# A change to a kernel

A Trainium2 kernel in raw Bass. Each change is traced through the code before it is run; then its result is given, and at the end why.

## The inputs

From the reference program:

~~~python
kernel_name = 'mk_xattn_ffn_d2_seqx_r4_27e445'
~~~

The reference program's inputs, by name, type and shape:

~~~text
x: float32 [4, 512, 256]
ctx_1024: float32 [4, 1601, 256]
mask_Bx1xSxS2_ik1: int32 [4, 1, 512, 1601]
L0_xattn_Wq: float32 [256, 256]
L0_xattn_bq: float32 [256]
L0_xattn_Wk: float32 [256, 256]
L0_xattn_bk: float32 [256]
L0_xattn_Wv: float32 [256, 256]
L0_xattn_bv: float32 [256]
L0_ffn_w_q: float32 [256, 512]
L0_ffn_w_k: float32 [256, 512]
L0_ffn_w_gate: float32 [256, 64]
L0_ffn_value_experts: float32 [8, 8, 256, 64]
L0_ffn_output_experts: float32 [8, 8, 64, 256]
L1_xattn_wq_w: float32 [256, 256]
L1_xattn_wq_b: float32 [256]
L1_xattn_wk_w: float32 [256, 256]
L1_xattn_wk_b: float32 [256]
L1_xattn_wv_w: float32 [256, 256]
L1_xattn_wv_b: float32 [256]
L1_xattn_fo_w: float32 [256, 256]
L1_xattn_fo_b: float32 [256]
L1_ffn_gate_weight: float32 [32, 256]
L1_ffn_gate_up_proj: float32 [32, 384, 256]
L1_ffn_down_proj: float32 [32, 256, 192]
~~~

## The kernel

This version passes the check below. Parts that the changes do not touch are left out, as marked.

~~~python
from contextlib import ExitStack, contextmanager
import numpy as np
import concourse.bass as bass
from concourse import mybir
ALU = mybir.AluOpType
ACT = mybir.ActivationFunctionType
AX_X = mybir.AxisListType.X
F32 = mybir.dt.float32
BF16 = mybir.dt.bfloat16
I32 = mybir.dt.int32
P = 128
NB, S, D = 4, 512, 256
SK = 1601
NT = S // P
NC = D // P
NKT = -(-SK // P)
# ... lines 17 to 25 left out
HC, DC = 16, 16
SCALE_C = float(D) ** -0.5
NG, GH = 4, 4
NS = 3
VW = 32
TERMS = [(0, 0), (0, 1), (0, 2), (1, 0), (1, 1), (2, 0)]
KROWS = len(TERMS) * DC
MASKED = -1e20
# ... lines 34 to 40 stand in the diff
        self.nc, self.ctx = nc, ctx
        self.sems = []
    def sb(self, ctx, name, shape, dt=F32):
        return ctx.enter_context(self.nc.sbuf_tensor(name, shape, dt))
    def sem(self, name):
        s = self.ctx.enter_context(self.nc.semaphore(name))
        self.sems.append(s)
        return s
    @contextmanager
    def semaphores(self):
        self.sems = []
        with ExitStack() as self.ctx:
# ... lines 53 to 66 left out
def norm_vector(v, k, n, x, xn):
    for t in range(NT):
        v.bn_stats(k.stats[:, t, :], x[:, t, :]).then_inc(n.stats, 1)
    for t in range(NT):
        v.wait_ge(n.stats, t + 1)
        v.bn_aggr(k.mv[:, t, :], k.stats[:, t, :]).then_inc(n.aggr, 1)
    v.wait_ge(n.std, 1)
    v.reciprocal(k.rstd[:, :], k.std[:, :]).then_inc(n.rstd, 1)
    v.wait_ge(n.rstd, 1)
    for t in range(NT):
        v.tensor_scalar(xn[:, t, :], x[:, t, :], k.mv[:, t, 0:1], k.rstd[:, t:t + 1],
                        ALU.subtract, ALU.mult).then_inc(n.normed, 1)
def norm_scalar(act, k, n):
    act.wait_ge(n.aggr, NT)
    k.nc.scalar.activation(k.std[:, :], k.mv[:, :, 1], ACT.Sqrt, bias=k.eps[:, 0:1]).then_inc(n.std, 1)
def norm_tensor(pe, k, n, xn):
    for t in range(NT):
        pe.wait_ge(n.normed, t + 1)
        for c in range(NC):
            mm = pe.transpose(k.ps[:, c, t * P:(t + 1) * P], xn[:, t, c * P:(c + 1) * P], k.ident[:, :])
    mm.then_inc(n.turned, 1)
def turned_scalar(act, k, n, xT):
    act.wait_ge(n.turned, 1)
    k.nc.scalar.copy(xT[:, 0, :], k.ps[:, 0, :]).then_inc(n.xT_a, 1)
def turned_vector(v, k, n, xT):
    v.wait_ge(n.turned, 1)
    v.tensor_copy(xT[:, 1, :], k.ps[:, 1, :]).then_inc(n.xT_v, 1)
def turned_wait(eng, n):
    eng.wait_ge(n.xT_a, 1)
    eng.wait_ge(n.xT_v, 1)
def setup(k, A):
# ... lines 98 to 108 stand in the diff
            g.memset(k.sel[:, :, :], 0.0).then_inc(ones_done, 1)
            g.memset(k.onesb[:, :], 1.0).then_inc(ones_done, 1)
            g.memset(k.before[:, :], 0.0).then_inc(ones_done, 1)
            g.wait_ge(ones_done, 6)
            g.affine_select(out=k.before[:, :], in_=k.before[:, :], compare_op=ALU.is_ge, fill=1.0, base=0,
                            pattern=[[-1, P]], channel_multiplier=1).then_inc(sel_done, 1)
            for m in (k.ident, k.identb):
                g.affine_select(out=m[:, :], in_=m[:, :], compare_op=ALU.not_equal, fill=1.0, base=0,
                                pattern=[[-1, P]], channel_multiplier=1).then_inc(sel_done, 1)
            g.affine_select(out=k.causal[:, :], in_=k.causal[:, :], compare_op=ALU.is_ge, fill=MASKED, base=0,
                            pattern=[[-1, P]], channel_multiplier=1).then_inc(sel_done, 1)
            for part in range(3):
                g.wait_ge(sel_done, 4 + part)
                v = k.sel[:, :, :].rearrange("p j (a i) -> p j a i", a=2)
                g.affine_select(out=v, in_=v, compare_op=ALU.not_equal, fill=1.0, base=-EB * part,
# ... lines 124 to 129 stand in the diff
            v.memset(k.gp[:, :, :], 0.0).then_inc(eps_done, 1)
            for i in range(KD):
                v.memset(k.number[:, i:i + 1], float(i + 1)).then_inc(eps_done, 1)
# ... lines 133 to 150 stand in the diff
    n = NormSems(k, "na")
    (ld_x, ld_ctxT, ld_ctx, q_mm, q_ev, qk_mm, qk_ev, kb_mm, kb_ev, s_mm, top, top2, bias, exped, turned,
     pt_v, pt_a, pv_mm, o_ev, f_mm, f_ev, rsum, xb_done) = (
        k.sem("a_" + x) for x in (
            "ld_x", "ld_ctxT", "ld_ctx", "q_mm", "q_ev", "qk_mm", "qk_ev", "kb_mm", "kb_ev", "s_mm", "top", "top2",
            "bias", "exp", "turned", "pt_v", "pt_a", "pv_mm", "o_ev", "f_mm", "f_ev", "rsum", "xb"))
    with ExitStack() as own:
        ctxN = k.sb(own, "ctxN", [P, NKT, D])
        qT = k.sb(own, "a_qT", [P, NC, S])
        qk = k.sb(own, "a_qk", [P, NC, S])
# ... lines 161 to 168 left out
        block = own.enter_context(nc.Block())
        @block.sync
        def _(sp):
            sp.dma_start(k.x[:, :, :], A["x"][bass.ds(b, 1)].rearrange("a (t p) d -> p (a t) d", p=P)).then_inc(ld_x, 16)
            sp.dma_start(ctxT[:, :, :], A["ctxT"][bass.ds(b, 1)].rearrange("a (c p) s -> p (a c) s", p=P)).then_inc(ld_ctxT, 16)
            sp.dma_start(ctxN[:, 0:NKT - 1, :], A["ctx"][bass.ds(b, 1), 0:P * (NKT - 1)].rearrange(
                "a (t p) d -> p (a t) d", p=P)).then_inc(ld_ctx, 16)
            sp.dma_start(ctxN[0:KW[-1], NKT - 1, :], A["ctx"][bass.ds(b, 1), P * (NKT - 1):SK].rearrange(
                "a p d -> p (a d)")).then_inc(ld_ctx, 16)
            for c in range(NC):
                sp.dma_start(k.vxB[:, c], A["B_vx"][c * P:(c + 1) * P].rearrange("p h n -> p h n")).then_inc(k.ld_vx, 16)
            for a in range(2):
                for h in range(0, HB, 4):
                    sp.dma_start(k.oxB[a * DB:(a + 1) * DB, h:h + 4], A["B_ox"][h:h + 4, :, a].rearrange(
                        "h j p n -> p h j n")).then_inc(k.ld_ox, 16)
        @block.gpsimd
        def _(g):
# ... lines 186 to 191 stand in the diff
            turned_wait(pe, n)
            for m in range(NC):
                for c in range(NC):
                    mm = pe.matmul(ps[:, 2 + m, :], k.wqA[:, c, m * P:(m + 1) * P], k.xT[:, c, :],
                                   start=c == 0, stop=c == NC - 1)
                mm.then_inc(q_mm, 1)
            pe.wait_ge(q_ev, NC)
            for m in range(NC):
# ... lines 200 to 261 left out
        def _(act):
            norm_scalar(act, k, n)
            turned_scalar(act, k, n, k.xT)
            for m in range(NC):
                act.wait_ge(q_mm, m + 1)
                nc.scalar.activation(qT[:, m, :], ps[:, 2 + m, :], ACT.Identity,
                                     bias=k.bqA[:, m:m + 1]).then_inc(q_ev, 1)
            for i in range(NT + 1):
                if i < NT:
                    act.wait_ge(bias, i + 1)
                    if i >= 2:
                        act.wait_ge(turned, NKC * (i - 1))
                    nc.scalar.activation(prob[:, i % 2, :], ps[:, 0:4, :].rearrange("p a n -> p (a n)")[:, 0:SK],
                                         ACT.Exp, bias=mx[:, 2, i:i + 1], scale=SCALE_A,
# ... lines 276 to 287 left out
        def _(v):
            v.wait_ge(ld_x, 16)
            norm_vector(v, k, n, k.x, k.xn)
# ... lines 291 to 305 left out
            for i in range(NT + 2):
                if i < NT:
# ... lines 308 to 313 left out
                    v.tensor_scalar(mx[:, 2, i:i + 1], mx[:, 1, i:i + 1], kb[:, i:i + 1], -SCALE_A, ALU.subtract,
                                    ALU.mult).then_inc(bias, 1)
# ... lines 316 to 323 left out
def attention_b(k, A, b):
# ... lines 325 to 337 left out
    with ExitStack() as own:
        qz = k.sb(own, "b_qz", [P, HB, S])
        kT = k.sb(own, "b_kT", [P, HB // 2, S])
# ... lines 341 to 350 left out
        oT = k.sb(own, "b_oT", [P, S])
        gr = k.sb(own, "b_gr", [P, 2, NT, EB])
        gT = k.sb(own, "b_gT", [P, S], BF16)
        og = k.sb(own, "b_og", [P, 2, NJ, S])
        gp = k.gp
        block = own.enter_context(nc.Block())
        @block.gpsimd
        def _(g):
            g.memset(qz[:, :, :], 0.0).then_inc(zero_q, 1)
            for u in range(HB * NT):
                h, t = u // NT, u % NT
                g.wait_ge(val_sum, u + 1)
                g.tensor_copy(val[:, t, h, 1, :], val[:, t, h, 0, :]).then_inc(val_two, 1)
        @block.tensor
        def _(pe):
            norm_tensor(pe, k, n, k.xn)
# ... lines 367 to 427 left out
            def values(h):
                pe.wait_ge(ev_a, 2 * h + 2)
                pe.wait_ge(ev_v, 6 * h + 1)
                pe.wait_ge(val_two, NT * (h + 1))
                if h >= 1:
                    pe.wait_ge(o_ev, h)
                for i in range(NT):
                    mm = pe.matmul(ps[:, 5, i * P:S],
                                   val[:, i, h, :, :].rearrange("p a d -> p (a d)"),
                                   pT[:, OFF[i]:OFF[i] + S - i * P], start=i == 0, stop=i == NT - 1)
                mm.then_inc(pv_mm, 1)
# ... lines 439 to 450 left out
            for h in range(HB):
# ... lines 452 to 454 left out
                values(h)
# ... lines 456 to 460 left out
        def _(act):
# ... lines 462 to 471 left out
            def probabilities(h):
                for o, t in enumerate(ORDER):
# ... lines 474 to 477 left out
                    nc.scalar.activation(prob[:, h % 2, POFF[t]:POFF[t] + (t + 1) * P],
                                         ps[:, bank, off:off + (t + 1) * P], ACT.Exp, bias=mx[:, h, t:t + 1],
# ... lines 480 to 495 left out
        def _(v):
            norm_vector(v, k, n, k.x, k.xn)
# ... lines 498 to 532 left out
            def maxima(h):
                for o, t in enumerate(ORDER):
                    v.wait_ge(s_mm, NT * h + DONE[o])
                    bank, off = SC[t]
                    v.tensor_reduce(mx[:, h, t:t + 1], ps[:, bank, off:off + (t + 1) * P], AX_X, ALU.max,
                                    negate=True).then_inc(top, 1)
# ... lines 539 to 556 left out
            maxima(0)
            for h in range(HB):
# ... lines 559 to 561 left out
                if h + 1 < HB:
                    maxima(h + 1)
# ... lines 564 to 584 left out
def context_c(k, A, b):
    nc, ps = k.nc, k.ps
    ld_ctxT = [k.sem(f"x_ld_ctxT{i}") for i in range(2)]
    (k_mm, k_ev, v_mm, v_ev, split_k, stored) = (
        k.sem("x_" + x) for x in ("k_mm", "k_ev", "v_mm", "v_ev", "split_k", "stored"))
    with ExitStack() as own:
# ... lines 591 to 595 left out
        block = own.enter_context(nc.Block())
        @block.sync
        def _(sp):
            for r in range(2):
                sp.dma_start(ctxT[:, r], A["ctxT"][bass.ds(2 * b + r, 1)].rearrange("a (c p) s -> p (a c) s", p=P)).then_inc(ld_ctxT[r], 16)
            for r in range(2):
                for m in range(NC):
                    sp.wait_ge(split_k, 4 * (NC * r + m + 1))
                    sp.dma_start(k.k_parts[bass.ds(2 * b + r, 1), :, m * P:(m + 1) * P, :].rearrange("a i p s -> p (a i) s"),
                                 k3[:, r, :, m, :]).then_inc(stored, 16)
                sp.wait_ge(v_ev, NKT * (r + 1))
                sp.dma_start(k.v_all[bass.ds(2 * b + r, 1), :, 0:NKT - 1].rearrange("a p t d -> p (a t) d"),
                             vf[:, r, 0:NKT - 1]).then_inc(stored, 16)
                sp.dma_start(k.v_all[bass.ds(2 * b + r, 1), 0:KW[-1], NKT - 1].rearrange("a p d -> p (a d)"),
                             vf[0:KW[-1], r, NKT - 1]).then_inc(stored, 16)
            sp.wait_ge(stored, 16 * 2 * (NC + 2))
        @block.tensor
        def _(pe):
# ... lines 614 to 632 left out
        def _(act):
            for r in range(2):
                for m in range(NC):
                    if r:
                        act.wait_ge(split_k, 4 * (m + 1) - 2)
                    for i in range(NKC):
                        act.wait_ge(k_mm, NKC * (NC * r + m) + i + 1)
                        nc.scalar.activation(kf[:, m, i * BANK:i * BANK + KC[i]], ps[:, i, 0:KC[i]], ACT.Identity,
                                             bias=k.bkC[:, m:m + 1]).then_inc(k_ev, 1)
        @block.vector
        def _(v):
            at = 0
            for r in range(2):
                for m in range(NC):
                    v.wait_ge(k_ev, NKC * (NC * r + m + 1))
                    if at >= 8:
                        v.wait_ge(split_k, at - 4)
                    at = split3(v, split_k, at, kf[:, m, :], [k3[:, r, i, m, :] for i in range(3)], rest[:, m % 2, :])
                for i in range(NKT):
                    n = NKT * r + i
                    v.wait_ge(v_mm, n + 1)
                    v.tensor_tensor(vf[0:KW[i], r, i, :], ps[0:KW[i], 4 + n % 4, 0:D], k.bvC[0:KW[i], :], ALU.add).then_inc(v_ev, 1)
def attention_c(k, A, b):
# ... lines 656 to 659 left out
    (ld_v, v_ev, q_mm, q_ev, split_q, stored, biasN, biasT, tail) = (
        k.sem("c_" + x) for x in ("ld_v", "v_ev", "q_mm", "q_ev", "split_q", "stored", "biasN", "biasT", "tail"))
    ld_k = [k.sem(f"d_ld_k{i}") for i in range(NS)]
    ld_q = [k.sem(f"d_ld_q{i}") for i in range(NS)]
    (ld_m, mx_mm, mx_v, neg, split_m, m_turned, m_row, s_mm, exped, pv_mm, acc_ev, acc_turned, o_rec,
     o_nat, o_turned, oT_a, oT_v, f_mm, f_ev, xb_done, saved, ones) = (
        k.sem("d_" + x) for x in (
            "ld_m", "mx_mm", "mx_v", "neg", "split_m", "m_turned", "m_row", "s_mm", "exp", "pv_mm",
            "acc_ev", "acc_turned", "o_rec", "o_nat", "o_turned", "oT_a", "oT_v", "f_mm", "f_ev", "xb", "saved", "ones"))
    NU = NT * GH * NKC
    with ExitStack() as own:
        kS = k.sb(own, "kS", [P, NS, GH, SK + SK % 2], BF16)
        qS = k.sb(own, "qS", [P, NS, GH, S], BF16)
# ... lines 673 to 675 left out
        mrow = k.sb(own, "d_mrow", [3 * GH, S], BF16)
        prob = k.sb(own, "d_prob", [P, 2, GH, S])
        acc = k.sb(own, "d_acc", [P, S])
        rec = k.sb(own, "d_rec", [P, NT, GH])
        oN = k.sb(own, "d_oN", [P, NT, D])
        oT = k.sb(own, "d_oT", [P, NC, S])
        xb = k.sb(own, "d_xb", [P, NT, D])
        maskN = k.sb(own, "maskN", [P, NT, SK], BF16)
        maskT = k.sb(own, "maskT", [P, NKT, S], BF16)
        vaug = k.sb(own, "vaug", [P, NKT, HC, VW])
        q3 = k.sb(own, "c_q3", [P, 3, NC, S], BF16)
        rawN = k.sb(own, "c_rawN", [P, 2, SK], I32)
        rawT = k.sb(own, "c_rawT", [P, 2, 2, S], I32)
        qf, rest = oT, oN[:, :, :].rearrange("p t d -> p (t d)").rearrange("p (c s) -> p c s", c=NC)
        vf = prob[:, :, :, :].rearrange("p a h s -> p (a h s)")[:, 0:NKT * D].rearrange("p (t d) -> p t d", d=D)
        block = own.enter_context(nc.Block())
# ... lines 692 to 696 left out
        @block.sync
        def _(sp):
            def load_k(g):
                for r, (i, j) in enumerate(TERMS):
                    sp.dma_start(kS[r * DC:(r + 1) * DC, g % NS, :, 0:SK], k.k_parts[bass.ds(b, 1), i, g * GH * DC:(g + 1) * GH * DC].rearrange(
                        "a (h d) s -> d (a h) s", d=DC)).then_inc(ld_k[g % NS], 16)
            def load_maskN(t):
                sp.dma_start(rawN[:, t % 2, :], A["mask"][bass.ds(b, 1), t * P:(t + 1) * P].rearrange(
# ... lines 705 to 710 stand in the diff
            for t in range(2, NT):
                sp.wait_ge(biasN, t - 1)
                load_maskN(t)
            for j, (i, w) in enumerate(pairs):
                if j >= 2:
                    sp.wait_ge(biasT, j - 1)
# ... lines 717 to 723 stand in the diff
            for g in range(NG):
                sp.wait_ge(m_row, g + 1)
                for i in range(3):
                    sp.dma_start(qS[KROWS + i:KROWS + i + 1, g % NS, :, :],
                                 mrow[i * GH:(i + 1) * GH, :]).then_inc(ld_m, 16)
                if g >= 1 and g + NS - 1 < NG:
                    sp.wait_ge(s_mm, 2 * NKT * g)
                    load_k(g + NS - 1)
                    load_q(sp, g + NS - 1)
            sp.wait_ge(f_ev, NT)
            sp.dma_start(k.x_mid[bass.ds(b, 1)].rearrange("a (t p) d -> p (a t) d", p=P), k.x[:, :, :]).then_inc(saved, 16)
            sp.wait_ge(saved, 16)
        @block.gpsimd
        def _(g):
            for i in range(NS):
                g.memset(kS[KROWS:KROWS + 3, i, :, :].rearrange("p h s -> p (h s)").bitcast(F32), TWO_ONES).then_inc(ones, 1)
            g.wait_ge(ones, NS)
            g.tensor_tensor(xb[:, :, :], k.x[:, :, :], k.boC[:, :].unsqueeze(1).to_broadcast([P, NT, D]),
                            ALU.add).then_inc(xb_done, 1)
            g.memset(vaug[:, :, :, DC:DC + 1], 1.0).then_inc(tail, 1)
            g.memset(vaug[:, :, :, DC + 1:VW], 0.0).then_inc(tail, 1)
            for j, (i, w) in enumerate(pairs):
                g.wait_ge(ld_maskT[j % 2], 16 * (j // 2 + 1))
                g.tensor_scalar(maskT[0:KW[i], i:i + w, :], rawT[0:KW[i], j % 2, 0:w, :], 0.0, MASKED, ALU.is_equal,
                                ALU.mult).then_inc(biasT, 1)
        @block.tensor
        def _(pe):
            def maxima(g, u):
                t, h, i = u // (GH * NKC), u // NKC % GH, u % NKC
                n = NU * g + u
                if u == 0:
                    pe.wait_ge(ld_q[g % NS], 16 * len(TERMS) * (g // NS + 1))
                    pe.wait_ge(ld_k[g % NS], 16 * len(TERMS) * (g // NS + 1))
                if n >= 2:
                    pe.wait_ge(mx_v, n - 1)
                pe.matmul(ps[:, 5 + n % 2, 0:KC[i]], qS[0:KROWS, g % NS, h, t * P:(t + 1) * P],
                          kS[0:KROWS, g % NS, h, i * BANK:i * BANK + KC[i]], start=True, stop=True).then_inc(mx_mm, 1)
            def turn_maxima(g):
                pe.wait_ge(split_m, 4 * (g + 1))
                if g >= 2:
                    pe.wait_ge(o_nat, g - 1)
                for t in range(NT):
                    mm = pe.transpose(ps[0:3 * GH, 7, 0:BANK // 2].bitcast(BF16)[:, t * P:(t + 1) * P],
                                      m3[:, t, :, :].rearrange("p a h -> p (a h)"), k.identb[:, :])
                mm.then_inc(m_turned, 1)
# ... lines 769 to 785 left out
            def values(g, i, between):
                w = KW[i]
                pe.wait_ge(exped, 2 * (NKT * g + i) + 2)
                if g == 0 and i == 0:
                    pe.wait_ge(tail, 2)
                    pe.wait_ge(v_ev, 2)
                if g >= 1 and i == 0:
                    pe.wait_ge(acc_ev, g)
# ... lines 794 to 800 stand in the diff
                pe.wait_ge(acc_ev, g + 1)
                pe.wait_ge(m_row, min(g + 2, NG))
                if g >= 1:
                    pe.wait_ge(o_nat, g)
                for t in range(NT):
                    mm = pe.transpose(ps[:, 7, t * P:(t + 1) * P], acc[:, t * P:(t + 1) * P], k.ident[:, :])
                mm.then_inc(acc_turned, 1)
            norm_tensor(pe, k, n, k.xn)
# ... lines 809 to 814 left out
            for u in range(NU):
                maxima(0, u)
            turn_maxima(0)
            for g in range(NG):
                chunks = iter(range(NU if g + 1 < NG else 0))
                def maximum():
                    u = next(chunks, None)
                    if u is not None:
                        maxima(g + 1, u)
                for i in range(NKT):
                    scores(g, i, 0, maximum)
                    scores(g, i, 1, maximum)
                    if i == 1 and g >= 1:
# ... lines 828 to 839 stand in the diff
                    pe.wait_ge(exped, 2 * NKT * NG)
                    pe.wait_ge(o_nat, NG)
                for c in range(NC):
                    mm = pe.transpose(ps[:, c, t * P:(t + 1) * P], oN[:, t, c * P:(c + 1) * P], k.ident[:, :])
            mm.then_inc(o_turned, 1)
            pe.wait_ge(oT_a, 1)
            pe.wait_ge(oT_v, 1)
            for t in range(NT):
# ... lines 848 to 854 left out
        def _(act):
            norm_scalar(act, k, n)
            turned_scalar(act, k, n, k.xT)
            for m in range(NC):
                act.wait_ge(q_mm, m + 1)
                nc.scalar.activation(qf[:, m, :], ps[:, 2 + m, :], ACT.Identity,
                                     bias=k.bqC[:, m:m + 1]).then_inc(q_ev, 1)
            act.wait_ge(split_q, 4)
            act.dma_start(k.q_parts.rearrange("i (c p) s -> p i c s", p=P), q3[:, :, :, :]).then_inc(stored, 16)
            act.wait_ge(stored, 16)
# ... lines 865 to 870 left out
            for g in range(NG):
# ... lines 872 to 886 left out
        def _(v):
            def maxima(g):
# ... lines 889 to 915 left out
                v.wait_ge(o_rec, g + 1)
                v.tensor_tensor(oN[:, :, GH * DC * g:GH * DC * (g + 1)].rearrange("p t (h c) -> p t h c", h=GH),
                                o[:, :, :, 0:DC], rec[:, :, :].unsqueeze(3).to_broadcast([P, NT, GH, DC]),
                                ALU.mult).then_inc(o_nat, 1)
            norm_vector(v, k, n, k.x, k.xn)
            turned_vector(v, k, n, k.xT)
            def bias(t):
                v.wait_ge(ld_maskN[t % 2], 16 * (t // 2 + 1))
                v.tensor_scalar(maskN[:, t, :], rawN[:, t % 2, :], 0.0, MASKED, ALU.is_equal,
                                ALU.mult).then_inc(biasN, 1)
            bias(0)
            bias(1)
            v.wait_ge(q_ev, NC)
            split3(v, split_q, 0, qf[:, :, :], [q3[:, i, :, :] for i in range(3)], rest)
            for t in range(2, NT):
                bias(t)
            v.wait_ge(biasN, NT)
            v.wait_ge(split_q, 4)
            maxima(0)
            for g in range(NG):
                if g + 1 < NG:
                    maxima(g + 1)
            outputs(NG - 2)
            outputs(NG - 1)
            v.wait_ge(o_turned, 1)
            v.tensor_copy(oT[:, 1, :], ps[:, 1, :]).then_inc(oT_v, 1)
# ... lines 942 to 945 left out
def route(k, A, b):
    nc, ps = k.nc, k.ps
    n = NormSems(k, "nd")
    (l_mm, l_top, l_sub, exped, top8, out8, picked, den, rden, weight, step, counted, slotted, saved) = (
        k.sem("r_" + x) for x in (
            "l_mm", "l_top", "l_sub", "exp", "top8", "out8", "picked", "den", "rden", "weight", "step", "counted",
            "slotted", "saved"))
    with ExitStack() as own:
# ... lines 954 to 956 left out
        best = k.sb(own, "r_best", [P, NT, KD])
        rest = k.sb(own, "r_rest", [P, NT, ED])
        sel = k.sb(own, "r_sel", [P, NT, ED])
        selb = k.sb(own, "r_selb", [P, NT, ED], BF16)
        dn = k.sb(own, "r_dn", [P, 2, NT])
        w = k.sb(own, "r_w", [P, NT, ED])
        c0 = k.sb(own, "r_c0", [P, NT, ED])
        c1 = k.sb(own, "r_c1", [P, NT, ED])
        ok = k.sb(own, "r_ok", [P, NT, ED])
        pos = k.sb(own, "r_pos", [P, NT, ED])
# ... lines 967 to 978 stand in the diff
                    mm = pe.matmul(ps[:, 2, t * ED:(t + 1) * ED], k.xT[:, c, t * P:(t + 1) * P], k.wgD[:, c, :],
                                   start=c == 0, stop=c == NC - 1)
            mm.then_inc(l_mm, 1)
            pe.wait_ge(picked, 2)
            for t in range(NT + 1):
                for i in range(min(t, NT)):
                    mm = pe.matmul(ps[:, 3, t * ED:(t + 1) * ED], k.onesb[:, :], selb[:, i, :], start=i == 0,
                                   stop=t == NT and i == NT - 1)
                if t < NT:
                    mm = pe.matmul(ps[:, 3, t * ED:(t + 1) * ED], k.before[:, :], selb[:, t, :], start=t == 0, stop=True)
            mm.then_inc(counted, 1)
        @block.scalar
        def _(act):
            norm_scalar(act, k, n)
            turned_scalar(act, k, n, k.xT)
            act.wait_ge(l_sub, 1)
# ... lines 995 to 1001 stand in the diff
            lps = ps[:, 2, 0:NT * ED].rearrange("p (t e) -> p t e", e=ED)
            v.tensor_reduce(lmax[:, :], lps, AX_X, ALU.max).then_inc(l_top, 1)
            v.wait_ge(l_top, 1)
            v.tensor_tensor(logit[:, :, :], lps, lmax[:, :].unsqueeze(2).to_broadcast(wide), ALU.subtract).then_inc(l_sub, 1)
            v.wait_ge(exped, 1)
            for t in range(NT):
                v.max(best[:, t, :], e[:, t, :]).then_inc(top8, 1)
# ... lines 1009 to 1029 left out
            four = [P, NT, KD, ED]
# ... lines 1031 to 1037 left out
            v.tensor_scalar(ok[:, :, :], pos[:, :, :], float(CAP), None, ALU.is_lt).then_inc(step, 1)
            v.tensor_tensor(c0[:, :, :] if z is not c0 else c1[:, :, :], pos[:, :, :],
                            k.base[:, :].unsqueeze(1).to_broadcast(wide), ALU.add).then_inc(step, 1)
            y = c0 if z is not c0 else c1
            v.wait_ge(step, m + 6)
            v.tensor_tensor(pos[:, :, :], y[:, :, :], ok[:, :, :], ALU.mult).then_inc(step, 1)
            v.wait_ge(step, m + 7)
            v.tensor_scalar(y[:, :, :], pos[:, :, :], float(NSLOT), None, ALU.add).then_inc(step, 1)
            v.wait_ge(step, m + 8)
            v.tensor_tensor(prod[:, :, :, :], hot[:, :, :, :], y[:, :, :].unsqueeze(2).to_broadcast(four),
                            ALU.mult).then_inc(step, 1)
# ... lines 1049 to 1074 stand in the diff
    nc, ps = k.nc, k.ps
    ld = [k.sem(f"e_ld{i}") for i in range(3)]
    (turned, bT_ev, g_mm, u_mm, silu, h_done, d_mm, o_ev, zero_row, zero_stored) = (
        k.sem("e_" + x) for x in ("turned", "bT_ev", "g_mm", "u_mm", "silu", "h", "d_mm", "o_ev", "zero_row", "zero_stored"))
    stored = [k.sem(f"e_stored{i}") for i in range(2)]
    FH = FD // 2
    with ExitStack() as own:
        up = k.sb(own, "e_up", [P, 3, NC, 2 * FD])
        down = k.sb(own, "e_down", [FH, 3, 2, D])
        buf = k.sb(own, "e_buf", [P, 3, 2, D])
        bT = k.sb(own, "e_bT", [P, 2, NC, CAP])
        sg = k.sb(own, "e_sg", [FH, 2, 2, CAP])
        hT = k.sb(own, "e_hT", [FH, 2, 2, CAP])
# ... lines 1088 to 1102 stand in the diff
                pe.wait_ge(ld[e % 3], 48 * (e // 3 + 1))
                if e >= 2:
                    pe.wait_ge(bT_ev, e - 1)
                for c in range(NC):
                    for s in range(2):
                        mm = pe.transpose(ps[:, e % 2, c * CAP + s * P:c * CAP + (s + 1) * P],
                                          buf[:, e % 3, s, c * P:(c + 1) * P], k.ident[:, :])
                mm.then_inc(turned, 1)
# ... lines 1111 to 1120 left out
            for e in range(ED):
# ... lines 1122 to 1126 left out
                for part, done in ((0, g_mm), (1, u_mm)):
                    for j in range(2):
                        for c in range(NC):
                            mm = pe.matmul(ps[0:FH, 2 + 2 * part + e % 2, j * CAP:(j + 1) * CAP],
# ... lines 1131 to 1137 left out
        def _(act):
            act.wait_ge(zero_row, 1)
            act.dma_start(k.table_out[NSLOT:NSLOT + 1, :], zrow[:, :]).then_inc(zero_stored, 16)
            def store(e):
                act.wait_ge(o_ev, e + 1)
                act.dma_start(k.table_out[e * CAP:(e + 1) * CAP].rearrange("(s p) d -> p s d", p=P),
                              o[:, e % 2]).then_inc(stored[e % 2], 16)
# ... lines 1145 to 1158 left out
            for i in range(2):
                act.wait_ge(stored[i], 16 * (ED // 2))
            act.wait_ge(zero_stored, 16)
        @block.vector
        def _(v):
            v.memset(zrow[:, :], 0.0).then_inc(zero_row, 1)
            def read_out(e):
                v.wait_ge(d_mm, e + 1)
                if e >= 2:
                    v.wait_ge(stored[e % 2], 16 * (e // 2))
                v.tensor_copy(o[:, e % 2].rearrange("p s d -> p (s d)"), ps[:, 6 + e % 2, :]).then_inc(o_ev, 1)
            for e in range(ED):
                v.wait_ge(silu, e + 1)
                v.wait_ge(u_mm, e + 1)
                if e >= 2:
                    v.wait_ge(d_mm, e - 1)
                v.tensor_tensor(hT[:, e % 2].rearrange("p c s -> p (c s)"), sg[:, e % 2].rearrange("p c s -> p (c s)"),
                                ps[0:FH, 4 + e % 2, :], ALU.mult).then_inc(h_done, 1)
                if e >= 1:
                    read_out(e - 1)
            read_out(ED - 1)
def combine(k, out):
    nc = k.nc
    NTT = NB * NT
    ld_x = [k.sem(f"g_x{i}") for i in range(2)]
    stored = [k.sem(f"g_out{i}") for i in range(2)]
    ld_w, acc = k.sem("g_ld_w"), k.sem("g_acc")
    with ExitStack() as own:
        slot = k.sb(own, "g_slot", [P, NB, NT * KD], I32)
        wk = k.sb(own, "g_wk", [P, NB, NT * KD])
        rows = k.sb(own, "g_rows", [P, 2, KD, D])
        x = k.sb(own, "g_x", [P, 2, D])
        block = own.enter_context(nc.Block())
# ... lines 1192 to 1194 left out
        def _(sp):
            sp.dma_start(slot[:, :, :], k.slots.rearrange("b p j -> p b j")).then_inc(ld_w, 16)
            sp.dma_start(wk[:, :, :], k.choice_w.rearrange("b p j -> p b j")).then_inc(ld_w, 16)
            for t in range(NTT + 1):
                if t < NTT:
                    if t >= 2:
                        sp.wait_ge(stored[t % 2], 16 * (t // 2))
                    sp.dma_start(x[:, t % 2, :], xt[t]).then_inc(ld_x[t % 2], 16)
                if t >= 1:
                    sp.wait_ge(acc, KD * t)
                    sp.dma_start(ot[t - 1], x[:, (t - 1) % 2, :]).then_inc(stored[(t - 1) % 2], 16)
            for i in range(2):
                sp.wait_ge(stored[i], 16 * (NTT // 2))
        @block.gpsimd
        def _(g):
            g.wait_ge(ld_w, 32)
            for t in range(NTT):
                if t >= 2:
                    g.wait_ge(acc, KD * (t - 1))
                for i in range(KD):
                    j = (t % NT) * KD + i
                    g.indirect_dma_start(out=rows[:, t % 2, i, :], out_offset=None, in_=k.table_out[:, :],
                                         in_offset=bass.IndirectOffsetOnAxis(ap=slot[:, t // NT, j:j + 1], axis=0),
                                         bounds_check=NSLOT, oob_is_err=False).then_inc(k.gathered[t % 2], 16)
        @block.vector
        def _(v):
            v.wait_ge(ld_w, 32)
            for t in range(NTT):
                v.wait_ge(ld_x[t % 2], 16 * (t // 2 + 1))
                v.wait_ge(k.gathered[t % 2], 16 * KD * (t // 2 + 1))
                for i in range(KD):
                    j = (t % NT) * KD + i
                    if i:
                        v.wait_ge(acc, KD * t + i)
                    v.scalar_tensor_tensor(out=x[:, t % 2, :], in0=rows[:, t % 2, i, :], scalar=wk[:, t // NT, j:j + 1],
                                           in1=x[:, t % 2, :], op0=ALU.mult, op1=ALU.add).then_inc(acc, 1)
class Row(Build):
    def __init__(self, nc, ctx):
        super().__init__(nc, ctx)
        def sb(name, shape, dt=F32):
            return self.sb(ctx, name, shape, dt)
        def dram(name, shape, dt):
            return nc.dram_tensor(name, shape, dt, kind="Internal").ap()
        self.ps = ctx.enter_context(nc.psum_tensor("ps", [P, 8, BANK], F32))
# ... lines 1239 to 1249 left out
        self.xn = sb("xn", [P, NT, D])
        self.xT = sb("xT", [P, NC, S])
# ... lines 1252 to 1258 left out
        self.q_parts = dram("q_parts", [3, D, S], BF16)
        self.k_parts = dram("k_parts", [NB, 3, D, SK], BF16)
        self.v_all = dram("v_all", [NB, P, NKT, D], F32)
        self.x_mid = dram("x_mid", [NB, S, D], F32)
        self.table_in = dram("table_in", [NSLOT, D], F32)
        self.table_out = dram("table_out", [NSLOT + 1, D], F32)
        self.slots = dram("slots", [NB, P, NT * KD], I32)
        self.choice_w = dram("choice_w", [NB, P, NT * KD], F32)
        self.onesb = sb("onesb", [P, P], BF16)
        self.before = sb("before", [P, P], BF16)
        self.number = sb("number", [P, KD])
# ... lines 1270 to 1276 stand in the diff
        for dst, src in ((self.wqA, "A_wq"), (self.wkTA, "A_wkT"), (self.wvA, "A_wv"), (self.wqB, "B_wq"),
                         (self.wkB, "B_wk"), (self.wgB, "B_wg"), (self.wqC, "C_wq"), (self.wkC, "C_wk"),
                         (self.wvC, "C_wv"), (self.woC, "C_wo"), (self.wgD, "D_wg")):
            yield dst[:, :, :], A[src].rearrange("(c p) n -> p c n", p=P)
        for dst, src in ((self.bqA, "A_bq"), (self.bkA, "A_bk"), (self.bqC, "C_bq"), (self.bkC, "C_bk")):
            yield dst[:, :], A[src]
        for dst, src in ((self.bvA, "A_bv"), (self.bvC, "C_bv"), (self.boC, "C_bo")):
            yield dst[:, :], A[src].partition_broadcast(P)
def program(nc, A, out):
    with ExitStack() as whole:
# ... lines 1287 to 1289 left out
        with nc.Fori(0, NB // 2) as b:
            with k.semaphores():
                context_c(k, A, b)
        with nc.Fori(0, NB) as b:
            with k.semaphores(), ExitStack() as second:
# ... lines 1295 to 1304 left out
def layouts(i):
# ... lines 1306 to 1308 left out
    ctx, mask = _np.asarray(i["ctx_1024"]), _np.asarray(i["mask_Bx1xSxS2_ik1"])[:, 0]
    T = lambda x: _np.asarray(x).T
    cols = lambda x: _np.asarray(x).reshape(-1, 128).T
    a = {
        "x": i["x"], "ctx": ctx, "ctxT": ctx.transpose(0, 2, 1), "mask": mask, "maskT": mask.transpose(0, 2, 1),
# ... lines 1314 to 1326 left out
def kernel(**inputs):
# ... lines 1328 to 1334 left out
    out = nc.dram_tensor("out_0", (NB, S, D), F32, kind="ExternalOutput").ap()
# ... lines 1336 to 1338 left out
~~~

## The check

Each version is built for the chip and then run in the instruction-level simulator with its race detector on. The run must end, and the outputs must be finite and agree with the reference within bounds. A version can fail by a data race, a semaphore race, a deadlock, NaN or inf, wrong values, a read of memory that it has not written, or a refusal by the build. The simulator fills memory that was never written with NaN and refuses most reads of bytes that still belong to an earlier tile.

## Change 1, to the kernel above

~~~diff
--- before.py
+++ after.py
@@ -34,7 +34,7 @@
 ED, KD = 32, 8
 CAP, FD = 256, 192
 NSLOT = ED * CAP
-ZFILL = 8
+ZFILL = NSLOT // S
 TWO_ONES = float(np.array(0x3F803F80, np.uint32).view(np.float32))
 class Build:
     def __init__(self, nc, ctx):
@@ -98,11 +98,12 @@
     nc = k.nc
     ones_done, sel_done, loaded, eps_done = (k.sem(x) for x in ("set_zero", "set_sel", "set_weights", "set_eps"))
     zeros_done = k.sem("set_zeros")
-    with ExitStack() as own:
-        zeros = k.sb(own, "zeros", [P, NSLOT * D // P // ZFILL])
-        block = own.enter_context(nc.Block())
+    with nc.Block(no_gpsimd_drain=True) as block:
         @block.gpsimd
         def _(g):
+            g.wait_ge(zeros_done, 2)
+            for i in range(ZFILL):
+                g.dma_start(k.table_in.rearrange("(i p t) d -> i p t d", i=ZFILL, p=P)[i], k.xr[:, :, :]).then_inc(k.scattered, 16)
             g.memset(k.ident[:, :], 0.0).then_inc(ones_done, 1)
             g.memset(k.identb[:, :], 0.0).then_inc(ones_done, 1)
             g.memset(k.causal[:, :], 0.0).then_inc(ones_done, 1)
@@ -124,6 +125,8 @@
                                 pattern=[[-2, NJ], [-1, 2], [0, DB]], channel_multiplier=1).then_inc(sel_done, 1)
         @block.vector
         def _(v):
+            v.memset(k.xr[:, :, :], 0.0).then_inc(zeros_done, 1)
+            v.memset(k.slot[:, :], NSLOT).then_inc(zeros_done, 1)
             v.memset(k.eps[:, :], EPS).then_inc(eps_done, 1)
             for e in range(EB):
                 v.memset(k.desc[:, e:e + 1], float(EB - e)).then_inc(eps_done, 1)
@@ -133,18 +136,21 @@
             for e in range(ED):
                 v.memset(k.base[:, e:e + 1], float(CAP * e - NSLOT)).then_inc(eps_done, 1)
             v.memset(k.carry[:, :], 0.0).then_inc(eps_done, 1)
-            v.memset(zeros[:, :], 0.0).then_inc(zeros_done, 1)
         @block.sync
         def _(sp):
-            sp.wait_ge(zeros_done, 1)
-            for i in range(ZFILL):
-                sp.dma_start(k.table_in.rearrange("(i p r) d -> i p (r d)", i=ZFILL, p=P)[i], zeros[:, :]).then_inc(k.zeroed, 16)
-            sp.wait_ge(k.zeroed, 16 * ZFILL)
             n = 0
             for dst, src in k.weights(A):
                 sp.dma_start(dst, src).then_inc(loaded, 16)
                 n += 1
             sp.wait_ge(loaded, 16 * n)
+def scatter_rows(g, k, b):
+    g.wait_ge(k.scattered, 16 * ZFILL + b * (16 * NT * KD))
+    for t in range(NT):
+        for i in range(KD):
+            j = t * KD + i
+            g.indirect_dma_start(out=k.table_in[:, :], out_offset=bass.IndirectOffsetOnAxis(
+                ap=k.slot[:, j:j + 1], axis=0), in_=k.xr[:, t, :], in_offset=None,
+                bounds_check=NSLOT - 1, oob_is_err=False).then_inc(k.scattered, 16)
 def attention_a(k, A, b):
     k.ld_vx, k.ld_ox = k.sem("ld_vx"), k.sem("ld_ox")
     nc, ps = k.nc, k.ps
@@ -186,6 +192,7 @@
             g.wait_ge(ld_x, 16)
             g.tensor_tensor(xb[:, :, :], k.x[:, :, :], k.bvA[:, :].unsqueeze(1).to_broadcast([P, NT, D]),
                             ALU.add).then_inc(xb_done, 1)
+            scatter_rows(g, k, b)
         @block.tensor
         def _(pe):
             norm_tensor(pe, k, n, k.xn)
@@ -705,6 +712,7 @@
                     "a p s -> p (a s)")).then_inc(ld_maskN[t % 2], 16)
             load_maskN(0)
             load_k(0)
+            sp.wait_ge(stored, 16)
             load_maskN(1)
             sp.dma_start(vf[:, 0:NKT - 1, :], k.v_all[bass.ds(b, 1), :, 0:NKT - 1, :].rearrange("a p t d -> p (a t) d")).then_inc(ld_v, 16)
             sp.dma_start(vf[0:KW[-1], NKT - 1, :], k.v_all[bass.ds(b, 1), 0:KW[-1], NKT - 1, :].rearrange("a p d -> p (a d)")).then_inc(ld_v, 16)
@@ -717,7 +725,6 @@
                 rows = KW[i + w - 1]
                 sp.dma_start(rawT[0:rows, j % 2, 0:w, :], A["maskT"][bass.ds(b, 1), i * P:i * P + (w - 1) * P + rows].rearrange(
                     "a (w p) s -> p (a w) s", w=w)).then_inc(ld_maskT[j % 2], 16)
-            sp.wait_ge(stored, 16)
             for g in range(1, NS):
                 load_k(g)
                 load_q(sp, g)
@@ -794,7 +801,7 @@
                 for h in range(GH):
                     mm = pe.matmul(ps[VW * h:VW * (h + 1), 4, :], vaug[0:w, i, GH * g + h, :],
                                    prob[0:w, i % 2, h, :], start=i == 0, stop=i == NKT - 1)
-                    if h == 1:
+                    if h % 2:
                         between()
                 mm.then_inc(pv_mm, 1)
             def turn_out(g):
@@ -828,12 +835,9 @@
                         turn_out(g - 1)
                     if i >= 1:
                         values(g, i - 1, maximum)
-                if g + 1 < NG:
-                    for u in chunks:
-                        maxima(g + 1, u)
-                values(g, NKT - 1, lambda: None)
-                if g + 1 < NG:
-                    turn_maxima(g + 1)
+                    if i == NKT - 1 and g + 1 < NG:
+                        turn_maxima(g + 1)
+                values(g, NKT - 1, maximum)
             turn_out(NG - 1)
             for t in range(NT):
                 if t == 0:
@@ -967,12 +971,11 @@
         hot = k.sb(own, "r_hot", [P, NT, KD, ED])
         prod = k.sb(own, "r_prod", [P, NT, KD, ED])
         slotf = k.sb(own, "r_slotf", [P, NT * KD])
-        slot = k.sb(own, "r_slot", [P, NT * KD], I32)
         wk = k.sb(own, "r_wk", [P, NT * KD])
         block = own.enter_context(nc.Block())
         @block.tensor
         def _(pe):
-            norm_tensor(pe, k, n, k.xn)
+            norm_tensor(pe, k, n, k.xr)
             turned_wait(pe, n)
             for t in range(NT):
                 for c in range(NC):
@@ -995,7 +998,8 @@
             nc.scalar.activation(e[:, :, :], logit[:, :, :], ACT.Exp).then_inc(exped, 1)
         @block.vector
         def _(v):
-            norm_vector(v, k, n, k.x, k.xn)
+            v.wait_ge(k.scattered, 16 * ZFILL + (b + 1) * (16 * NT * KD))
+            norm_vector(v, k, n, k.x, k.xr)
             turned_vector(v, k, n, k.xT)
             wide = [P, NT, ED]
             v.wait_ge(l_mm, 1)
@@ -1049,26 +1053,15 @@
             v.wait_ge(step, m + 9)
             v.tensor_reduce(slotf[:, :], prod[:, :, :, :].rearrange("p t k e -> p (t k) e"), AX_X, ALU.add).then_inc(step, 1)
             v.wait_ge(step, m + 10)
-            v.tensor_copy(slot[:, :], slotf[:, :]).then_inc(slotted, 1)
+            v.tensor_copy(k.slot[:, :], slotf[:, :]).then_inc(slotted, 1)
             v.tensor_tensor(prod[:, :, :, :], hot[:, :, :, :], w[:, :, :].unsqueeze(2).to_broadcast(four),
                             ALU.mult).then_inc(step, 1)
             v.wait_ge(step, m + 11)
             v.tensor_reduce(wk[:, :], prod[:, :, :, :].rearrange("p t k e -> p (t k) e"), AX_X, ALU.add).then_inc(slotted, 1)
-        @block.gpsimd
-        def _(g):
-            g.wait_ge(slotted, 1)
-            g.wait_ge(k.zeroed, 16 * ZFILL)
-            for t in range(NT):
-                for i in range(KD):
-                    j = t * KD + i
-                    g.indirect_dma_start(out=k.table_in[:, :], out_offset=bass.IndirectOffsetOnAxis(
-                        ap=slot[:, j:j + 1], axis=0), in_=k.xn[:, t, :], in_offset=None,
-                        bounds_check=NSLOT - 1, oob_is_err=False).then_inc(k.scattered, 16)
-            g.wait_ge(k.scattered, (b + 1) * (16 * NT * KD))
         @block.sync
         def _(sp):
             sp.wait_ge(slotted, 2)
-            sp.dma_start(k.slots[bass.ds(b, 1)].rearrange("a p j -> p (a j)"), slot[:, :]).then_inc(saved, 16)
+            sp.dma_start(k.slots[bass.ds(b, 1)].rearrange("a p j -> p (a j)"), k.slot[:, :]).then_inc(saved, 16)
             sp.dma_start(k.choice_w[bass.ds(b, 1)].rearrange("a p j -> p (a j)"), wk[:, :]).then_inc(saved, 16)
             sp.wait_ge(saved, 32)
 def experts(k, A):
@@ -1088,15 +1081,20 @@
         o = k.sb(own, "e_o", [P, 2, 2, D])
         zrow = k.sb(own, "e_zrow", [1, D])
         block = own.enter_context(nc.Block())
+        @block.gpsimd
+        def _(g):
+            scatter_rows(g, k, NB)
         @block.sync
         def _(sp):
             for e in range(ED):
                 if e >= 3:
                     sp.wait_ge(d_mm, e - 2)
                 i = e % 3
-                sp.dma_start(buf[:, i], k.table_in[e * CAP:(e + 1) * CAP].rearrange("(s p) d -> p s d", p=P)).then_inc(ld[i], 16)
                 sp.dma_start(up[:, i], A["D_up"][e].rearrange("(c p) f -> p c f", p=P)).then_inc(ld[i], 16)
                 sp.dma_start(down[:, i], A["D_down"][e].rearrange("(j f) d -> f j d", f=FH)).then_inc(ld[i], 16)
+                if e == 0:
+                    sp.wait_ge(k.scattered, 16 * ZFILL + 16 * NT * KD * (NB + 1))
+                sp.dma_start(buf[:, i], k.table_in[e * CAP:(e + 1) * CAP].rearrange("(s p) d -> p s d", p=P)).then_inc(ld[i], 16)
         @block.tensor
         def _(pe):
             def turn(e):
@@ -1270,7 +1268,8 @@
         self.base = sb("base", [P, ED])
         self.carry = sb("carry", [P, ED])
         self.wgD = sb("wgD", [P, NC, ED])
-        self.zeroed = ctx.enter_context(nc.semaphore("zeroed"))
+        self.xr = sb("xr", [P, NT, D])
+        self.slot = sb("slot", [P, NT * KD], I32)
         self.scattered = ctx.enter_context(nc.semaphore("scattered"))
         self.gathered = [ctx.enter_context(nc.semaphore(f"gathered{i}")) for i in range(2)]
     def weights(self, A):
~~~

### Trace

1. Hunks in order.
- `ZFILL` goes from 8 to `NSLOT // S` = 16.
- Setup loses `zeros` and uses `nc.Block(no_gpsimd_drain=True)`. GpSimd now zero-fills `table_in` from `k.xr`, on `k.scattered`.
- Vector memsets `k.xr` and `k.slot`, and the old sync zero fill goes.
- A new helper `scatter_rows` is called in `attention_a` and `experts`.
- In `attention_c`, `sp.wait_ge(stored, 16)` moves up, between `load_k(0)` and `load_maskN(1)`.
- `values` calls `between()` for h = 1 and 3. The tail maxima loop goes, and `turn_maxima(g + 1)` moves to i = NKT-1.
- `route` normalises into `k.xr`, waits on `k.scattered` in Vector, writes `k.slot`, and loses its GpSimd block.
- `experts` scatters the last rows, and sync loads `buf` third, after a wait.
- `Row` gains `xr` and `slot`, and loses `zeroed`.

2. Zero fill. `(i p t) d` with i = 16, p = 128 gives t = 4, so each DMA writes 512 rows of 256, the shape of `xr` [128, 4, 256]. 16 × 512 = 8192 = `NSLOT`. GpSimd waits `zeros_done` 2, which only the two Vector memsets supply, so the source and `slot` are written first. `scattered` reaches 256.

3. Scatter counts. One call issues 4 × 8 = 32 DMAs, adding 512. For b = 0 the wait is 256, and the slots all hold 8192, above `bounds_check=NSLOT - 1` = 8191, so no row is meant to land. `scattered` becomes 768, and `route` waits 256 + 1 × 512 = 768. For b = 3 the call waits 1792 and ends at 2304, which is what `route` waits. `experts` waits 256 + 2048 = 2304, ends at 2816, and sync waits 256 + 512 × 5 = 2816. All waits ask for the full total, so no partial DMA increment meets them.

4. Could `xr` or `slot` be overwritten while the scatters read them? Both are rewritten only in `route`, by Vector, after the full count for that batch. `norm_tensor` reads `xr` after `normed`. The closing line is `v.wait_ge(k.scattered, 16 * ZFILL + (b + 1) * (16 * NT * KD))`, and the later `slot` copy follows it in Vector order.

5. Who writes `slot` for other readers? `v.tensor_copy(k.slot[:, :], slotf[:, :])` increments `slotted`. Sync waits `slotted` 2, stores, and waits `saved` 32. The next scatter is in a later block. The experts' `buf` load for e = 0 waits 2816, and later loads follow on the same sync queue. Each `ld[i]` still receives 48 per use.

6. Setup's block option. The last `affine_select` on `k.sel` is not waited on by a printed line (`sel_done` waits reach 6). What the option omits, and how `semaphores()` clears (lines 53 to 66), is left out. This stays a possible semaphore race that the printed lines cannot decide.

7. Space. `xr` adds 4 × 256 × 4 = 4096 bytes and the persistent `slot` 128 bytes. The total in `attention_c` cannot be formed, because several allocations are left out.

8. Moved wait in `attention_c`. What fills `stored`? The printed increment is on Scalar: `act.wait_ge(split_q, 4)`, then `act.dma_start(k.q_parts..., q3...).then_inc(stored, 16)`. That increment therefore needs `split_q` = 4.

9. What fills `split_q`? Vector's `split3(v, split_q, 0, qf..., q3..., rest)`. Its order on the Vector queue is `norm_vector`, `turned_vector`, `bias(0)`, `bias(1)`, `v.wait_ge(q_ev, NC)`, then `split3`. The Trainium skill's PSUM page states that the VectorE queue is strict FIFO, and a wait there holds what follows.

10. What do the two bias calls need? `bias(0)` waits `ld_maskN[0]` >= 16 × (0 // 2 + 1) = 16, supplied by `load_maskN(0)` before the moved wait. `bias(1)` waits `ld_maskN[1]` >= 16. In the printed code index 1 is incremented by t = 1 and by t = 3. `load_maskN(1)` is now the line after `sp.wait_ge(stored, 16)`, and t = 3 comes later still, behind `sp.wait_ge(biasN, t - 1)` = 2.

11. Values by hand at b = 0: sync issues `load_maskN(0)` and `load_k(0)`, then stops with `stored` = 0. Vector completes `bias(0)` (`biasN` = 1) and stops at `bias(1)` with `ld_maskN[1]` = 0. Scalar evaluates `qf`, raises `q_ev`, then stops with `split_q` = 0. Sync waits for Scalar, Scalar for Vector, and Vector for sync.

12. Could another path break the ring? `stored` has no other printed increment in `attention_c`. GpSimd does only the `kS` memsets, `xb`, `vaug` and `maskT` work, and the `rawT` loads come from sync too. Tensor's maxima wait for `ld_q`, which also lies behind `stored`. In the earlier form `stored` was waited after every mask load, so `bias(1)` could finish first. The ring closes on every schedule.

13. `maxima` pacing. NU = 4 × 4 × 4 = 64 units per group. `turn_maxima(g + 1)` at i = 12 needs all 64 issued. `values` has been called 12 times with two calls each, giving 24, so `scores` must supply 40 over its 26 calls. The number inside `scores` is left out, so this stays open. It is reached only after the ring in step 11.

14. Weighing. The scatter counts and the lifetime of `xr` hold. The setup drain option, the space total and the `scores` count rest on unseen lines. The three-engine ring in the first trip of `attention_c` is certain from printed lines, so the forecast is that the run stops there with sync, Scalar and Vector waiting on one another.

Verdict before the run: it deadlocks (chance of passing: 3 in 100).

### Result

The version failed with a semaphore race.

~~~text
SemaphoreRace: SP (I-193) clears semaphore 104:set_sel from 7 to 0 but is not ordered after these increments of it, which may then land after it:
  Pool (I-97) (incremented it to 7)
~~~

## Trying a fix

Step 6 left this open: clearing `set_sel` from 7 to 0 is unordered after Pool's last `affine_select`, since `sel_done` waits stop at 6 under `no_gpsimd_drain=True`. A Pool wait for 7 is needed. The ring of steps 8 to 12, hidden behind it, needs `load_maskN(1)` before the `stored` wait.

~~~diff
--- before.py
+++ after.py
@@ -124,4 +124,5 @@
                 g.affine_select(out=v, in_=v, compare_op=ALU.not_equal, fill=1.0, base=-EB * part,
                                 pattern=[[-2, NJ], [-1, 2], [0, DB]], channel_multiplier=1).then_inc(sel_done, 1)
+            g.wait_ge(sel_done, 7)
         @block.vector
         def _(v):
@@ -713,6 +714,6 @@
             load_maskN(0)
             load_k(0)
+            load_maskN(1)
             sp.wait_ge(stored, 16)
-            load_maskN(1)
             sp.dma_start(vf[:, 0:NKT - 1, :], k.v_all[bass.ds(b, 1), :, 0:NKT - 1, :].rearrange("a p t d -> p (a t) d")).then_inc(ld_v, 16)
             sp.dma_start(vf[0:KW[-1], NKT - 1, :], k.v_all[bass.ds(b, 1), 0:KW[-1], NKT - 1, :].rearrange("a p d -> p (a d)")).then_inc(ld_v, 16)
~~~

Pool now leaves setup only after all seven `set_sel` increments, so the clear should follow them. With mask 1 issued before the `stored` wait, Vector reaches `split3`, Scalar stores `q3`, and sync resumes; later `load_q` calls remain behind `stored`. The patch adds no storage and no count. The chief remaining risk is that the unseen `scores` calls issue fewer than 40 units before `turn_maxima(g + 1)`; the space total is also open. Chance of passing: 73 in 100.

The patched version passed the check.

The run confirms that this version passes; it was not run on a chip. The first hunk cures the race. The second opens the ring, but no run showed that deadlock or tested either hunk alone. The ring does not strictly need `load_maskN(1)` ahead of the wait: moving `bias(1)` behind `split3` would also open it. Nor must the wait for 7 stand on Pool: a wait for 7 on another engine, with the clear ordered after it, would also order the last increment. Given up are the place of the moved wait ahead of that load, and Pool's freedom to leave setup before its last `affine_select` is done.

## Why change 1 failed

The deciding rule, that a clear must be ordered after every increment, comes from the message. Before the change the last `affine_select` was just as unwaited; what protected it was, very likely, the block's default drain of Pool.

The Trainium skill's PSUM page supports the harm on a chip: dispatch is not completion, and an engine's attached increment fires on completion. A late increment could leave a stale 1. No chip run shows it.

The trace in hindsight. Step 6 found the place and left it: "This stays a possible semaphore race that the printed lines cannot decide." It assumed that the hidden clearing code had to be seen. The printed lines already gave the increments, the highest wait and an option whose name removes Pool's drain. The check's list of failures also names a semaphore race, though it does not spell out a clear that is not ordered after an increment.

Step 14 therefore ranked wrongly. It put the ring ahead as certain and listed the drain option among things resting on unseen lines, although setup runs before `attention_c`.

The ring of steps 8 to 12 recounts correctly from the printed lines. It was not seen in a run, because the race came first, and the patched version does not have it. The pass also answers step 13's open count for the patched version: the tail maxima did not stall there.

To carry over. When a block drops its drain of an engine, count that engine's increments of each semaphore against the highest value waited on, because an increment that no wait counts may then have nothing that orders it before the clear. Rank such a fault in setup ahead of a deadlock in a later phase.
